# A change to a kernel

A Trainium2 kernel in Tile for eight cores. Each change is traced through the code before it is run; then its result is given, and at the end why.

## The inputs

From the reference program:

~~~python
kernel_name = 'mk_xattn_ffn_d1_seqx_r8_160c64'
~~~

The reference program's inputs, by name, type and shape, before any split over the cores:

~~~text
x: bfloat16 [4, 256, 256]
ctx_1024: bfloat16 [4, 256, 128]
L0_xattn_Wq: bfloat16 [128, 128]
L0_xattn_bq: bfloat16 [128]
L0_xattn_Wk: bfloat16 [128, 128]
L0_xattn_bk: bfloat16 [128]
L0_ffn_gate_w: bfloat16 [8, 256]
L0_ffn_w_gate: bfloat16 [8, 128, 256]
L0_ffn_w_up: bfloat16 [8, 128, 256]
L0_ffn_w_down: bfloat16 [8, 256, 128]
L0_ffn_sh_gate: bfloat16 [256, 256]
L0_ffn_sh_up: bfloat16 [256, 256]
L0_ffn_sh_down: bfloat16 [256, 256]
L0_ffn_se_gate_w: bfloat16 [1, 256]
~~~

## The kernel

This version passes the check below.

~~~python
import ml_dtypes
import numpy as np
import concourse.bass as bass
import concourse.tile as tile
from concourse import mybir
from concourse.libnrt import PhysicalAddress, get_dma_mask_from_physical, logical_to_physical_core_id
F32 = mybir.dt.float32
BF16 = mybir.dt.bfloat16
FP16 = mybir.dt.float16
ALU = mybir.AluOpType
ACTF = mybir.ActivationFunctionType
AX = mybir.AxisListType
ENG = mybir.EngineType
EPS = 1e-5
N_RANKS = 8
GROUPS = ((1, 2, 3), (4, 5, 6), (7,))
PARTS = {k: ((0, 128), (128, 256)) if k < 4 else ((0, 256),) for k in range(1, 8)}
R8 = ("core_a", "core_b", "hbm")
def input_shard_spec():
    return {
        "x": (("core_a", "core_b"), "hbm", None),
        "ctx_1024": (("core_a", "core_b"), None, None),
        "L0_ffn_w_gate": (R8, None, None),
        "L0_ffn_w_up": (R8, None, None),
        "L0_ffn_w_down": (R8, None, None),
        "L0_ffn_sh_gate": (R8, None),
        "L0_ffn_sh_up": (R8, None),
        "L0_ffn_sh_down": (R8, None),
    }
def rank_phys(arm, r):
    return logical_to_physical_core_id(arm.logical - arm.logical % 8 + r)
def kernel(tc, ins, outs):
    nc = tc.nc
    with (
        tc.sbuf_pool(name="sb", bufs=1) as sb,
        tc.psum_pool(name="ps", bufs=1) as psp,
        tc.manual_schedule(),
    ):
        body(tc, nc, sb, psp, ins, outs[0])
def split_bf16(v):
    hi = float(np.float32(v).astype(ml_dtypes.bfloat16))
    lo = float(np.float32(v - hi).astype(ml_dtypes.bfloat16))
    return hi, lo
def body(tc, nc, sb, psp, ins, out):
    def sbt(name, shape, dt=BF16):
        return sb.tile(shape, dt, name=name, tag=name)
    def pst(bank, shape, dt=F32):
        return psp.tile(shape, dt, name=f"ps{bank}", tag=f"ps{bank}")
    PE, V, A, G, S = nc.tensor, nc.vector, nc.scalar, nc.gpsimd, nc.sync
    mm = PE.matmul
    wq_sb = sbt("wq_sb", [128, 128])
    wk_sb = sbt("wk_sb", [128, 128])
    ctx_sb = sbt("ctx_sb", [128, 2, 128])
    x_sb = sbt("x_sb", [128, 256])
    wg_sb = sbt("wg_sb", [128, 256])
    wu_sb = sbt("wu_sb", [128, 256])
    wd_sb = sbt("wd_sb", [128, 2, 128])
    ws_sb = sbt("ws_sb", [96, 256])
    bq_sb = sbt("bq_sb", [128, 1])
    gw_sb = sbt("gw_sb", [9, 256])
    S.dma_start(out=wq_sb[:], in_=ins["L0_xattn_Wq"][:])
    S.dma_start(out=wk_sb[:], in_=ins["L0_xattn_Wk"][:])
    S.dma_start(out=wg_sb[:], in_=ins["L0_ffn_w_gate"][:].rearrange("e h c -> (e h) c"))
    S.dma_start(out=x_sb[:], in_=ins["x"][:].rearrange("b l d -> (b l) d"))
    S.dma_start(out=wu_sb[:], in_=ins["L0_ffn_w_up"][:].rearrange("e h c -> (e h) c"))
    S.dma_start(out=gw_sb[0:8, :], in_=ins["L0_ffn_gate_w"][:])
    S.dma_start(out=wd_sb[:], in_=ins["L0_ffn_w_down"][:].rearrange("e (j p) h -> p (e j) h", p=128))
    A.preload_act_table(ACTF.Exp)
    ident = sbt("ident", [128, 128])
    junk = sbt("junk", [128, 128])
    jmat = sbt("jmat", [128, 2, 258])
    mhalf = sbt("mhalf", [128, 1], F32)
    mask = sbt("mask", [128, 9], F32)
    epsc = sbt("epsc", [128, 2])
    e_hi, e_lo = split_bf16((256 * EPS) ** 0.5)
    V.memset(ident[:], 0.0)
    V.memset(jmat[:], -1.0 / 256)
    V.memset(jmat[:, :, 256:257], 1.0 / 256)
    V.memset(junk[:], 0.0)
    V.memset(mhalf[:], -0.5)
    V.memset(mask[:, 8:9], 1.0)
    V.memset(epsc[:, 0:1], e_hi)
    V.memset(epsc[:, 1:2], e_lo)
    G.dma_start(out=ctx_sb[:], in_=ins["ctx_1024"][:].rearrange("b (p j) c -> p (b j) c", j=2))
    G.dma_start(out=bq_sb[:], in_=ins["L0_xattn_bq"][:].unsqueeze(1))
    G.affine_select(
        out=ident[:], in_=ident[:], compare_op=ALU.not_equal, fill=1.0, base=0,
        pattern=[[-1, 128]], channel_multiplier=1,
    )
    G.dma_start(out=ws_sb[0:32, :], in_=ins["L0_ffn_sh_gate"][:])
    G.dma_start(out=ws_sb[32:64, :], in_=ins["L0_ffn_sh_up"][:])
    G.dma_start(out=ws_sb[64:96, :], in_=ins["L0_ffn_sh_down"][:])
    G.dma_start(out=gw_sb[8:9, :], in_=ins["L0_ffn_se_gate_w"][:])
    for k in range(2):
        G.affine_select(
            out=jmat[:, k, 0:256], in_=jmat[:, k, 0:256], compare_op=ALU.not_equal,
            fill=1.0 - 1.0 / 256, base=k, pattern=[[-1, 256]], channel_multiplier=2,
        )
    mg = sbt("mg", [128, 2, 128])
    mu = sbt("mu", [128, 2, 128])
    ms = sbt("ms", [128, 2, 96])
    md = sbt("md", [128, 2, 128])
    wgT = sbt("wgT", [128, 8, 2, 128])
    wuT = sbt("wuT", [128, 8, 2, 128])
    wsT = sbt("wsT", [128, 8, 2, 96])
    wdT = sbt("wdT", [128, 8, 2, 128])
    every = sbt("every", [128, N_RANKS, 256])
    mine = sbt("mine", [128, 256])
    def flat(t):
        return t[:].rearrange("p r a b -> p r (a b)")
    def odd_even(t, k):
        return t[:].rearrange("p (c j) -> p j c", j=2)[:, k, :]
    with tc.collective(
        replica_groups=[list(range(N_RANKS))],
        shared_outs=[wgT[:], wuT[:], wsT[:], wdT[:], every[:]], sems=4 + len(GROUPS),
    ) as cc:
        s_g, s_u, s_s, s_d, *s_y = cc.sems
        def share(dst, src, sem):
            inc = cc.remote_dma_broadcast_einops(
                flat(dst), src[:].rearrange("p a b -> p (a b)"), remote_sem=sem, repeat="R p f -> S p R f")
            cc.wait_inc(sem, inc, acquire=[dst[:]])
        ps_j = pst(5, [128, 128])
        def warm(n):
            for _ in range(n):
                mm(ps_j[:], junk[:], junk[:], start=True, stop=True)
        warm(14)
        ps_a = pst(1, [128, 128])
        mm(ps_a[:], wq_sb[:], wk_sb[:], start=True, stop=True)
        a_hi = sbt("a_hi", [128, 128])
        a_lo = sbt("a_lo", [128, 128])
        A.copy(out=a_hi[:], in_=ps_a[:])
        ctxT = sbt("ctxT", [128, 256])
        ps_ct = [pst(0, [128, 128], BF16), pst(6, [128, 128], BF16)]
        for k in range(2):
            PE.transpose(ps_ct[k][:], ctx_sb[:, k, :], ident[:])
        for k in range(2):
            A.copy(out=ctxT[:, 128 * k:128 * k + 128], in_=ps_ct[k][:])
        V.tensor_tensor(out=a_lo[:], in0=ps_a[:], in1=a_hi[:], op=ALU.subtract)
        st1 = sbt("st1", [128, 6], F32)
        mv1 = sbt("mv1", [128, 2], F32)
        ve1 = sbt("ve1", [128, 1], F32)
        rstd1 = sbt("rstd1", [128, 1], F32)
        V.bn_stats(out=st1[:], in_=x_sb[:])
        V.bn_aggr(out=mv1[:], in_=st1[:])
        V.tensor_scalar(out=ve1[:], in0=mv1[:, 1:2], scalar1=EPS, scalar2=None, op0=ALU.add)
        u_hi = sbt("u_hi", [128, 2, 128])
        u_lo = sbt("u_lo", [128, 2, 128])
        ps_u = [pst(2, [128, 128]), pst(3, [128, 128])]
        ps_w = pst(4, [128, 2, 128], BF16)
        for c in range(2):
            PE.transpose(ps_w[:, c, :], wg_sb[:, c * 128:(c + 1) * 128], ident[:])
        for k in range(2):
            mm(ps_u[k][:], wk_sb[:], bq_sb[:].to_broadcast([128, 128]), start=True, stop=False)
        A.copy(out=mg[:], in_=ps_w[:])
        share(wgT, mg, s_g)
        for k in range(2):
            mm(ps_u[k][:], a_hi[:], ctxT[:, 128 * k:128 * k + 128], start=False, stop=False)
            mm(ps_u[k][:], a_lo[:], ctxT[:, 128 * k:128 * k + 128], start=False, stop=True)
        for k in range(2):
            A.copy(out=u_hi[:, k, :], in_=ps_u[k][:])
        for k in range(2):
            V.tensor_tensor(out=u_lo[:, k, :], in0=ps_u[k][:], in1=u_hi[:, k, :], op=ALU.subtract)
        G.tensor_tensor(out=rstd1[:], in0=ve1[:], in1=mhalf[:], op=ALU.pow)
        ps_x = pst(6, [128, 2, 128], BF16)
        for k in range(2):
            PE.transpose(ps_x[:, k, :], odd_even(x_sb, k), ident[:])
        xT = sbt("xT", [128, 2, 128])
        V.tensor_copy(out=xT[:], in_=ps_x[:])
        ps_e = [pst(0, [128, 256]), pst(1, [128, 256])]
        ps_wu = pst(5, [128, 2, 128], BF16)
        def turn_up(c):
            PE.transpose(ps_wu[:, c, :], wu_sb[:, c * 128:(c + 1) * 128], ident[:])
        mm(ps_e[0][:], u_hi[:, 0, :], ctxT[:], start=True, stop=False)
        turn_up(0)
        mm(ps_e[0][:], u_lo[:, 0, :], ctxT[:], start=False, stop=True)
        turn_up(1)
        mm(ps_e[1][:], u_hi[:, 1, :], ctxT[:], start=True, stop=False)
        mm(ps_e[1][:], u_lo[:, 1, :], ctxT[:], start=False, stop=True)
        A.copy(out=mu[:], in_=ps_wu[:])
        share(wuT, mu, s_u)
        ps_wd = pst(4, [128, 2, 224], BF16)
        for c in range(2):
            PE.transpose(ps_wd[:, c, 128:224], ws_sb[:, c * 128:(c + 1) * 128], ident[0:96, 0:96])
        for j in range(2):
            PE.transpose(ps_wd[:, j, 0:128], wd_sb[:, j, :], ident[:])
        ps_g = pst(7, [128, 2, 16], BF16)
        for k in range(2):
            PE.transpose(ps_g[:, k, 0:9], odd_even(gw_sb, k), ident[0:9, 0:9])
        pe = sbt("pe", [128, 2, 256], FP16)
        pb = sbt("pb", [128, 2, 256], FP16)
        nmax = sbt("nmax", [128, 2], F32)
        ssum = sbt("ssum", [128, 2], F32)
        rsum = sbt("rsum", [128, 2], F32)
        for k in range(2):
            V.tensor_reduce(out=nmax[:, k:k + 1], in_=ps_e[k][:], axis=AX.X, op=ALU.max, negate=True)
        for k in range(2):
            A.activation(pe[:, k, :], ps_e[k][:], ACTF.Exp, bias=nmax[:, k:k + 1], accum_out=ssum[:, k:k + 1])
        A.preload_act_table(ACTF.Silu)
        xh = sbt("xh", [128, 256])
        gwT = sbt("gwT", [128, 2, 9])
        V.tensor_scalar(out=xh[:], in0=x_sb[:], scalar1=mv1[:, 0:1], scalar2=rstd1[:], op0=ALU.subtract, op1=ALU.mult)
        ps_y = pst(6, [128, 260])
        for k in range(2):
            mm(ps_y[:, 256:257], ident[:], epsc[:, k:k + 1], start=k == 0, stop=k == 1)
        for m in range(2):
            mm(ps_y[:, 0:256], xT[:, m, :], jmat[:, m, 0:256], start=m == 0, stop=False)
        ps_xh = pst(5, [128, 2, 128], BF16)
        for k in range(2):
            PE.transpose(ps_xh[:, k, :], odd_even(xh, k), ident[:])
        ps_gc = pst(7, [128, 2, 9])
        ps_xt = [pst(0, [128, 128]), None]
        def x_part(m):
            for k in range(2):
                mm(ps_xt[m][:], jmat[:, k, 128 * m:128 * m + 128], xT[:, k, :], start=k == 0, stop=False)
        gw_hi = sbt("gw_hi", [128, 2, 9])
        gw_lo = sbt("gw_lo", [128, 2, 9])
        xhT = sbt("xhT", [128, 2, 128])
        def inverse(k):
            V.reciprocal(out=rsum[:, k:k + 1], in_=ssum[:, k:k + 1])
        def normalise(k):
            V.tensor_scalar(out=pb[:, k, :], in0=pe[:, k, :], scalar1=rsum[:, k:k + 1], scalar2=None, op0=ALU.mult)
        inverse(0)
        V.tensor_scalar(out=gwT[:], in0=ps_g[:, :, 0:9], scalar1=0.5, scalar2=None, op0=ALU.mult)
        for k in range(2):
            for m in range(2):
                mm(ps_gc[:, k, :], jmat[:, m, 0:256].rearrange("p (c j) -> p j c", j=2)[:, k, :], gwT[:, m, :], start=m == 0, stop=m == 1)
        x_part(0)
        rstd1x2 = sbt("rstd1x2", [128, 1], F32)
        normalise(0)
        inverse(1)
        V.tensor_scalar(out=rstd1x2[:], in0=rstd1[:], scalar1=2.0, scalar2=None, op0=ALU.mult)
        normalise(1)
        V.tensor_copy(out=gw_hi[:], in_=ps_gc[:])
        V.tensor_copy(out=xhT[:], in_=ps_xh[:])
        V.tensor_tensor(out=gw_lo[:], in0=ps_gc[:], in1=gw_hi[:], op=ALU.subtract)
        ptc = sbt("ptc", [128, 2, 258])
        ps_pa = [pst(2, [128, 128]), pst(3, [128, 128])]
        ps_pb = [pst(1, [128, 130]), pst(5, [128, 130])]
        for m in range(2):
            for n in range(2):
                mm(ps_pa[n][:], pb[:, m, n * 128:(n + 1) * 128], jmat[:, m, 0:128], start=m == 0, stop=m == 1)
        for n in range(2):
            for m in range(2):
                mm(ps_pb[n][:, 0:129], pb[:, m, n * 128:(n + 1) * 128], jmat[:, m, 128:257], start=m == 0, stop=m == 1)
        ps_g2 = pst(7, [128, 2, 2, 9])
        for n in range(2):
            for m in range(2):
                mm(ps_g2[:, 0, n, :], pb[:, m, n * 128:(n + 1) * 128], gw_hi[:, m, :], start=m == 0, stop=False)
                mm(ps_g2[:, 0, n, :], pb[:, m, n * 128:(n + 1) * 128], gw_lo[:, m, :], start=False, stop=m == 1)
        i = 0
        for n in range(2):
            for g in (gw_hi, gw_lo):
                mm(ps_g2[:, 1, 0, :], xT[:, n, :], g[:, n, :], start=i == 0, stop=i == 3)
                i += 1
        for n in range(2):
            V.tensor_copy(out=ptc[:, n, 0:128], in_=ps_pa[n][:])
        V.tensor_copy(out=ptc[:, 0, 128:257], in_=ps_pb[0][:, 0:129])
        A.copy(out=ptc[:, 1, 128:257], in_=ps_pb[1][:, 0:129])
        A.copy(out=ms[:], in_=ps_wd[:, :, 128:224])
        share(wsT, ms, s_s)
        rt_hi = sbt("rt_hi", [128, 2, 9])
        rt_lo = sbt("rt_lo", [128, 2, 9])
        s0 = sbt("s0", [128, 9], F32)
        s0x2 = sbt("s0x2", [128, 8], F32)
        V.tensor_copy(out=rt_hi[:], in_=ps_g2[:, 0])
        x1T = sbt("x1T", [128, 2, 128])
        def attend_t(m):
            for n in range(2):
                mm(ps_xt[m][:], ptc[:, n, 128 * m:128 * m + 128], xhT[:, n, :], start=False, stop=n == 1)
        attend_t(0)
        A.copy(out=x1T[:, 0, :], in_=ps_xt[0][:])
        ps_xt[1] = pst(3, [128, 128])
        x_part(1)
        for n in range(2):
            mm(ps_y[:, 0:256], xhT[:, n, :], ptc[:, n, 0:256], start=False, stop=n == 1)
        attend_t(1)
        V.tensor_tensor(out=rt_lo[:], in0=ps_g2[:, 0], in1=rt_hi[:], op=ALU.subtract)
        V.tensor_copy(out=s0[:], in_=ps_g2[:, 1, 0, :])
        V.tensor_scalar(out=s0x2[:], in0=s0[:, 0:8], scalar1=2.0, scalar2=None, op0=ALU.mult)
        V.tensor_copy(out=x1T[:, 1, :], in_=ps_xt[1][:])
        sq = sbt("sq", [128, 258])
        ve2 = sbt("ve2", [128, 1], F32)
        rstd2 = sbt("rstd2", [128, 1], F32)
        y_sb = sbt("y_sb", [128, 256])
        A.activation(sq[:, 0:257], ps_y[:, 0:257], ACTF.Square, scale=1.0 / 16, accum_out=ve2[:])
        G.tensor_tensor(out=rstd2[:], in0=ve2[:], in1=mhalf[:], op=ALU.pow)
        A.copy(out=md[:], in_=ps_wd[:, :, 0:128])
        share(wdT, md, s_d)
        def project(dst, w, lo, hi):
            for c in range(2):
                mm(dst, x1T[:, c, :], w[:, lo:hi, c, :], start=c == 0, stop=c == 1)
        def project_shared(dst, lo):
            for c in range(2):
                mm(dst, x1T[:, c, :], wsT[:, :, c, lo:lo + 32], start=c == 0, stop=c == 1)
        sgl = sbt("sgl", [128, 10, 128])
        act = sbt("act", [128, 10, 128])
        actT = sbt("actT", [128, 10, 128])
        diag = sbt("diag", [128, 9, 128])
        def silu(e, src):
            A.activation(sgl[:, e:e + 2, :], src, ACTF.Silu, scale=rstd2[:])
        def gate(e, src):
            V.tensor_tensor(out=act[:, e:e + 2, :], in0=src, in1=sgl[:, e:e + 2, :], op=ALU.mult)
        def diag_g(e, n):
            G.affine_select(
                out=diag[:, e:e + n, :], in_=cu[:, e:e + n].unsqueeze(2).to_broadcast([128, n, 128]),
                compare_op=ALU.is_equal, fill=0.0, base=0, pattern=[[0, n], [-1, 128]], channel_multiplier=1,
            )
        def turn(e, dst):
            mm(dst, act[:, e, :], diag[:, min(e, 8), :], start=True, stop=True)
        def down(h, *experts):
            for e in experts:
                rhs = wdT[:, e, h, :] if e < 8 else wsT[:, 4 * h:4 * h + 4, e - 8, 64:96]
                mm(ps_o[h][:], actT[:, e, :], rhs, start=h == 0 and e == 0, stop=e == 7)
        def pair(t):
            return t[:].rearrange("p (a b) c -> p a (b c)", a=2)
        def gu(e, bg, bu):
            g, u = pst(bg, [128, 2, 128]), pst(bu, [128, 2, 128])
            project(g[:], wgT, e, e + 2)
            project(u[:], wuT, e, e + 2)
            return g, u
        g0, u0, g2, u2 = (pst(b, [128, 2, 128]) for b in (2, 5, 1, 0))
        def half(dst, w, e, c):
            mm(dst[:], x1T[:, c, :], w[:, e:e + 2, c, :], start=c == 0, stop=c == 1)
        quad = ((g0, wgT, 0), (g2, wgT, 2), (u0, wuT, 0), (u2, wuT, 2))
        ps_s = pst(7, [128, 9])
        i = 0
        for g in (rt_hi, rt_lo):
            for n in range(2):
                mm(ps_s[:], xT[:, n, :], g[:, n, :], start=i == 0, stop=i == 3)
                i += 1
        for part in quad[:3]:
            half(*part, 0)
        for n in range(2):
            mm(ps_y[:, 258:259], xhT[:, n, :], ptc[:, n, 256:257], start=n == 0, stop=n == 1)
        half(*quad[3], 0)
        for part in quad:
            half(*part, 1)
        sc = sbt("sc", [128, 9], F32)
        top = sbt("top", [128, 8], F32)
        sc2 = sbt("sc2", [128, 8], F32)
        mu2 = sbt("mu2", [128, 1], F32)
        mhr = sbt("mhr", [128, 9], F32)
        th = sbt("th", [128, 9], F32)
        cu = sbt("cu", [128, 9], F32)
        V.scalar_tensor_tensor(out=sc[:], in0=ps_s[:], scalar=rstd1[:], in1=s0[:], op0=ALU.mult, op1=ALU.add)
        V.scalar_tensor_tensor(out=sc2[:], in0=ps_s[:, 0:8], scalar=rstd1x2[:], in1=s0x2[:], op0=ALU.mult, op1=ALU.add)
        V.max(out=top[:], in_=sc[:, 0:8])
        V.tensor_tensor(out=mu2[:], in0=ps_y[:, 258:259], in1=mv1[:, 0:1], op=ALU.add)
        V.scalar_tensor_tensor(
            out=sc[:, 0:8], in0=sc2[:], scalar=top[:, 0:1], in1=top[:, 1:2].to_broadcast([128, 8]),
            op0=ALU.subtract, op1=ALU.subtract)
        V.tensor_scalar(out=mask[:, 0:8], in0=sc2[:], scalar1=0.5, scalar2=top[:, 1:2], op0=ALU.mult, op1=ALU.is_ge)
        G.tensor_scalar(out=mhr[:], in0=mask[:], scalar1=rstd2[:], scalar2=0.5, op0=ALU.mult, op1=ALU.mult)
        V.tensor_scalar(out=y_sb[:], in0=ps_y[:, 0:256], scalar1=mu2[:], scalar2=None, op0=ALU.add)
        A.activation(th[:], sc[:], ACTF.Tanh, scale=rstd2[:])
        silu(0, g0[:])
        V.scalar_tensor_tensor(out=cu[:], in0=th[:], scalar=1.0, in1=mhr[:], op0=ALU.add, op1=ALU.mult)
        gate(0, u0[:])
        diag_g(0, 2)
        diag_g(2, 4)
        diag_g(6, 3)
        g4, u4 = pst(4, [128, 2, 128]), pst(3, [128, 2, 128])
        project(g4[:], wgT, 4, 6)
        project(u4[:], wuT, 4, 6)
        silu(2, g2[:])
        gate(2, u2[:])
        silu(4, g4[:])
        gs, us = pst(7, [128, 8, 32]), pst(6, [128, 8, 32])
        g6, u6 = pst(2, [128, 2, 128]), pst(5, [128, 2, 128])
        project_shared(gs[:], 0)
        project(g6[:], wgT, 6, 8)
        project_shared(us[:], 32)
        silu(8, pair(gs))
        gate(4, u4[:])
        t0 = pst(1, [128, 2, 128])
        turn(0, t0[:, 0, :])
        turn(1, t0[:, 1, :])
        project(u6[:], wuT, 6, 8)
        silu(6, g6[:])
        gate(8, pair(us))
        A.copy(out=actT[:, 0:2, :], in_=t0[:])
        t2 = pst(4, [128, 2, 128])
        turn(2, t2[:, 0, :])
        turn(3, t2[:, 1, :])
        ps_o = [pst(3, [128, 128]), pst(0, [128, 128])]
        mm(ps_o[1][:], ident[:], y_sb[:, 128:256], start=True, stop=False)
        gate(6, u6[:])
        t4 = pst(7, [128, 2, 128])
        turn(4, t4[:, 0, :])
        turn(5, t4[:, 1, :])
        A.copy(out=actT[:, 2:4, :], in_=t2[:])
        A.copy(out=actT[:, 4:6, :], in_=t4[:])
        t8 = pst(6, [128, 2, 128])
        turn(8, t8[:, 0, :])
        turn(9, t8[:, 1, :])
        V.tensor_copy(out=actT[:, 8:10, :], in_=t8[:])
        down(0, 0, 1)
        down(1, 0, 1)
        t6 = pst(2, [128, 128])
        t7 = pst(1, [128, 128])
        turn(6, t6[:])
        turn(7, t7[:])
        A.copy(out=actT[:, 6, :], in_=t6[:])
        V.tensor_copy(out=actT[:, 7, :], in_=t7[:])
        down(0, 2, 3, 4, 5)
        down(1, 2)
        down(0, 8, 9)
        down(1, 3)
        down(0, 6, 7)
        down(1, 4, 5, 8, 9, 6, 7)
        V.tensor_tensor(out=mine[:, 0:128], in0=ps_o[0][:], in1=y_sb[:, 0:128], op=ALU.add)
        A.copy(out=mine[:, 128:256], in_=ps_o[1][:])
        loaded = (wq_sb, wk_sb, ctx_sb, x_sb, wg_sb, wu_sb, wd_sb, ws_sb, bq_sb, gw_sb, wgT, wuT, wsT, wdT)
        S.keepalive_nop([S.lower_ap(t[:]) for t in loaded])
        S.clobber_nop([S.lower_ap(t[64:96]) for t in (mg, mu, ms, md)])
        for t in (mg, mu, ms, md):
            G.memset(t[0:1, 0, 0:1], 0.0)
        out_v = out[:].rearrange("b l d -> (b l) d").rearrange("(r p) d -> p r d", p=128)
        for arm in tc.SwitchCoreId([ENG.Pool, ENG.SP], n=128):
            r = arm.logical % 8
            me = arm.pa.phys
            root = rank_phys(arm, 0)
            root_pa = PhysicalAddress.from_phys(root)
            if r != 0:
                for lo, hi in PARTS[r]:
                    cc.remote_dma(
                        every[:, r, lo:hi], mine[:, lo:hi], remote_sem=s_y[[r in g for g in GROUPS].index(True)],
                        pid=root_pa.pnc, routing_id=root_pa.rid, dma_engine_mask=get_dma_mask_from_physical(me, root),
                    )
            else:
                nc.sync.dma_start(out=out_v[:, 0, :], in_=mine[:])
                S.keepalive_nop([S.lower_ap(wq_sb[:])])
                for group, sem in zip(GROUPS, s_y):
                    rows = slice(group[0], group[-1] + 1, group[1] - group[0] if len(group) > 1 else 1)
                    total = sum(
                        len(PARTS[k]) * bin(get_dma_mask_from_physical(rank_phys(arm, k), root)).count("1") for k in group)
                    cc.wait_inc(sem, total, acquire=[every[:, k, :] for k in group])
                    nc.sync.dma_start(out=out_v[:, rows, :], in_=every[:, rows, :])
~~~

## The check

Each version is built for the chip and then run in the instruction-level simulator with its race detector on. The run must end, and the outputs must be finite and agree with the reference within bounds. A version can fail by a data race, a semaphore race, a deadlock, NaN or inf, wrong values, a read of memory that it has not written, or a refusal by the build. The simulator fills memory that was never written with NaN and refuses most reads of bytes that still belong to an earlier tile. Tile gives a tile its slot at its first write; tiles of one tag take their slots in the order in which the code first writes them, while other ready work may be reordered; a deadlock over slots is found when the kernel is built.

## Change 1, to the kernel above

~~~diff
--- before.py
+++ after.py
@@ -283,7 +283,7 @@
         rstd2 = sbt("rstd2", [128, 1], F32)
         y_sb = sbt("y_sb", [128, 256])
         A.activation(sq[:, 0:257], ps_y[:, 0:257], ACTF.Square, scale=1.0 / 16, accum_out=ve2[:])
-        G.tensor_tensor(out=rstd2[:], in0=ve2[:], in1=mhalf[:], op=ALU.pow)
+        G.tensor_scalar(out=rstd2[:], in0=ve2[:], scalar1=-0.5, scalar2=None, op0=ALU.pow)
         A.copy(out=md[:], in_=ps_wd[:, :, 0:128])
         share(wdT, md, s_d)
         def project(dst, w, lo, hi):
~~~

### Trace

1. The diff has one hunk. It replaces `G.tensor_tensor(out=rstd2[:], in0=ve2[:], in1=mhalf[:], op=ALU.pow)` with `G.tensor_scalar(out=rstd2[:], in0=ve2[:], scalar1=-0.5, scalar2=None, op0=ALU.pow)`. It touches `rstd2`, `ve2` (both [128, 1] F32, SBUF) and drops one read of `mhalf`. No bank, semaphore, tag or loop index is altered.

2. Operands and memory. `ve2 = sbt("ve2", [128, 1], F32)` and `rstd2 = sbt("rstd2", [128, 1], F32)` come from the SBUF pool. The Trainium skill (PSUM page) bars GpSimd from PSUM; neither operand is there. The output covers 128 partitions × 1 column, the input the same, so the shapes agree. The scalar is an immediate, so no third tensor is read.

3. Is the form `tensor_scalar` legal on GpSimd? The kernel issues `G.tensor_scalar(out=mhr[:], in0=mask[:], scalar1=rstd2[:], scalar2=0.5, op0=ALU.mult, op1=ALU.mult)` on the same engine, with one pointer scalar and one immediate 0.5. So the instruction and an fp32 immediate are accepted there. The form with `scalar2=None` and one op appears only on Vector, for instance `V.tensor_scalar(out=ve1[:], ..., scalar1=EPS, scalar2=None, op0=ALU.add)`. The argument shape is that of the same builder method name; an engine-specific refusal of a missing second scalar is not shown by any line.

4. Is `pow` accepted as `op0` of a tensor-scalar on GpSimd? The printed code uses `ALU.pow` on GpSimd in `tensor_tensor` at both rstd sites, so the operator exists in that engine's elementwise arithmetic. The Trainium skill does not say which ALU operators the scalar form takes. The two forms share the ALU enum, and pow with an immediate exponent is an ordinary scalar use. This remains the one unproved legality point, with no line that speaks against it.

5. Operand order and value. In the old form the result is `in0 ** in1` = ve2 ** (−0.5). In the scalar form `in0 op scalar` is the order: `op0=ALU.subtract` with `scalar1=mv1[:, 0:1]` in the `xh` line gives x − mean, which confirms in0 on the left without a reverse flag. So the new line gives ve2 ** (−0.5). The constant −0.5 is exact in fp32, and `V.memset(mhalf[:], -0.5)` held the same number. For ve2 = 4 both give 0.5.

6. Could the base be zero, negative or unwritten? `A.activation(sq[:, 0:257], ps_y[:, 0:257], ACTF.Square, scale=1.0 / 16, accum_out=ve2[:])` writes ve2 as a sum of squares over 257 columns. Column 256 holds e_hi + e_lo from the `epsc` matmuls, near sqrt(256·1e-5) ≈ 0.0506; squared and scaled by 1/256 it adds about 1e-5. Thus ve2 ≥ about 1e-5, and the power is at most about 316: finite. The write precedes the read in the code, and the dependency is on the tile `ve2`, named as `in0` in the new line, so the ACT-to-Pool wait is still derived.

7. Readers of rstd2. `silu` uses `scale=rstd2[:]`, `A.activation(th[:], sc[:], ACTF.Tanh, scale=rstd2[:])` uses it on ACT, and `mhr` on Pool. Each still names the tile written by the new instruction, so each still gets an edge. The Pool pair works partition by partition: core k writes rstd2 partitions 16k to 16k+15 and reads the same ones in `mhr`, so the stale read across Q7 cores does not apply.

8. What goes with the dropped read of `mhalf`? The tile keeps its memset and the reader `G.tensor_tensor(out=rstd1[:], in0=ve1[:], in1=mhalf[:], op=ALU.pow)`. It is therefore written and read still; no tile is left without an accessor. The removed Vector-to-Pool wait for `mhalf` was already met at the rstd1 line earlier on the same Pool queue, so no later Pool instruction relied on the second one.

9. Neighbours on Pool under `tc.manual_schedule()`: before it stands the rstd1 power and the share traffic, after it the `share(wdT, md, s_d)` broadcast and `mhr`. The instruction keeps its engine and place, so queue order is unchanged, and no semaphore count moves: the `cc.wait_inc` amounts come from `inc` and the masks. No new slot cycle can form, since the line names only SBUF tiles, every SBUF tag has one tile and none is added.

10. Weighing: the riskiest new access is the GpSimd scalar power on `ve2`. Its data closes by the `accum_out=ve2[:]` line, its value by the exact −0.5 and in0-first order. What stays open is only acceptance of `pow` in the scalar form on that engine, a small risk of refusal. The forecast is a pass.

Verdict before the run: it passes the check (chance of passing: 91 in 100).

### Result

The version was refused by the build.

~~~text
AssertionError: tensor_scalar on nc.gpsimd: op0=pow and op1=bypass must each be one of bypass, add, subtract, mult, max, min, is_equal, is_gt, is_ge, is_le, is_lt, the Pool engine's TENSOR_SCALAR op set (neuron-cc: NCC_IXCG966 "Instruction engine check failed (Pool)"; a bit-vector op pair is a Vector-engine-only form there, NCC_IBIR766). not_equal and the bit-vector ops run on nc.vector.tensor_scalar; divide, pow, mod and abs_max on neither engine's tensor_scalar
~~~

## Why change 1 failed

Another version passed the same check. Against the failing version:

~~~diff
--- before.py
+++ after.py
@@ -14,7 +14,7 @@
 EPS = 1e-5
 N_RANKS = 8
 GROUPS = ((1, 2, 3), (4, 5, 6), (7,))
-PARTS = {k: ((0, 128), (128, 256)) if k < 4 else ((0, 256),) for k in range(1, 8)}
+PARTS = {k: ((0, 128), (128, 256)) if k == 3 else ((0, 256),) for k in range(1, 8)}
 R8 = ("core_a", "core_b", "hbm")
 def input_shard_spec():
     return {
@@ -283,7 +283,7 @@
         rstd2 = sbt("rstd2", [128, 1], F32)
         y_sb = sbt("y_sb", [128, 256])
         A.activation(sq[:, 0:257], ps_y[:, 0:257], ACTF.Square, scale=1.0 / 16, accum_out=ve2[:])
-        G.tensor_scalar(out=rstd2[:], in0=ve2[:], scalar1=-0.5, scalar2=None, op0=ALU.pow)
+        G.tensor_tensor(out=rstd2[:], in0=ve2[:], in1=mhalf[:], op=ALU.pow)
         A.copy(out=md[:], in_=ps_wd[:, :, 0:128])
         share(wdT, md, s_d)
         def project(dst, w, lo, hi):
~~~

The changed line `G.tensor_scalar(out=rstd2[:], in0=ve2[:], scalar1=-0.5, scalar2=None, op0=ALU.pow)` asks the Pool engine's scalar form for a power. The message states the deciding rule: on `nc.gpsimd`, a `tensor_scalar` must take each of `op0` and `op1` from bypass, add, subtract, mult, max, min and the comparisons is_equal, is_gt, is_ge, is_le, is_lt. The line omits the second op, which the message shows as `op1=bypass`; that one is in the set. `pow` is not, so the assertion fires on `op0` while the kernel is being built. The message adds that `pow` runs on neither engine's `tensor_scalar`, so the Vector engine would not have taken this form either.

The repair's second hunk restores `G.tensor_tensor(out=rstd2[:], in0=ve2[:], in1=mhalf[:], op=ALU.pow)`. That computes the same ve2 ** (-0.5) through the tensor-tensor form, with the exponent read from `mhalf`, and the passing kernel was built with it. It removes the refused instruction rather than hiding it.

On a chip. The build refuses this version, so no program exists and nothing reaches a chip.

The trace in hindsight. Step 4 is where the trace went wrong. From `ALU.pow` in `G.tensor_tensor` it took the operator to exist in Pool's scalar form, calling it "an ordinary scalar use". Step 10 then priced this open point as "a small risk of refusal". Step 3 had found the only Pool `tensor_scalar` in the kernel, `mhr`, which uses `ALU.mult` twice; no `tensor_scalar` on either engine uses `pow`. Both powers go through `G.tensor_tensor` with a memset tile `mhalf` of -0.5, an odd detour for a constant, which hinted that the scalar form was closed but did not prove it. The doubt in step 3 about `scalar2=None` was aimed at the wrong argument: the message objects to `pow`, and bypass is allowed. Step 9 places the `share(wdT, md, s_d)` broadcast in the Pool order without a line that shows it; nothing rests on that.

To carry over. When a change swaps a Pool `tensor_tensor` for `tensor_scalar`, check the operator against the op set of that instruction on that engine: `pow` accepted in the one form does not make it legal in the other.
